# A change to a kernel

A Trainium2 kernel in raw Bass. Each change is traced through the code before it is run; then its result is given, and at the end why.

## The inputs

The reference program's inputs, by name, type and shape:

~~~text
x: float32 [8, 256, 320]
ctx_768: float32 [8, 77, 192]
L0_xattn_Wq: float32 [320, 320]
L0_xattn_Wk: float32 [192, 320]
L0_xattn_Wv: float32 [192, 320]
L0_xattn_Wq_ca: float32 [4, 320]
L0_xattn_Wk_ca: float32 [192, 320]
L0_xattn_Wv_ca: float32 [192, 320]
L0_xattn_Wout: float32 [320, 320]
L0_xattn_b_out: float32 [320]
L1_xattn_Wq: float32 [320, 320]
L1_xattn_Wk: float32 [192, 320]
L1_xattn_Wv: float32 [192, 320]
L1_xattn_Wo: float32 [320, 320]
L1_xattn_bo: float32 [320]
~~~

## The kernel

This version passes the check below. Parts that the changes do not touch are left out, as marked.

~~~python
import concourse.bass as bass
from concourse import mybir
from contextlib import ExitStack
import numpy as np
B, SQ, H = 8, 256, 320
CTX, CAD, T = 77, 192, 4
QT = SQ // 128
CK = CAD // 2
XG = [112, 112, 96]
HEADS0, D0, KEYS0 = 8, 40, CTX - T
HG0 = [3, 3, 2]
G0 = [h * D0 for h in HG0]
HEADS1, D1, KEYS1 = 20, 16, CTX
HG1 = [7, 7, 6]
TILES0 = [2, 2, 2]
TILES1 = [5, 5, 4]
T0, T1 = sum(TILES0), sum(TILES1)
V0C, V1C = 3 * D0 + 3, 7 * D1 + 7
CCOL = HEADS0 * CAD
NC = CCOL // 128
PAIRS = HEADS0 // 2
HT = HEADS0 * T
SCALE0, SCALE1 = float(D0) ** -0.5, float(D1) ** -0.5
JOBS_A, JOBS_B = 32, 24
USES_A, USES_B = JOBS_A // 4, JOBS_B // 4
A_Q01, A_Q2G, A_CS, A_SM, A_M, A_ST, A_CT, A_CU, A_U, A_S2, A_TR, A_EX, A_O = (
    0, 1, 2, 8, 11, 12, 15, 21, 23, 26, 27, 28, 29)
B_Q, B_SM, B_M, B_ST, B_U, B_O = 0, 2, 10, 12, 19, 22
def pieces(heads, keys):
    out = []
    for h in range(heads):
        k = 0
        while k < keys:
            tile, row = divmod(h * keys + k, 128)
            n = min(keys - k, 128 - row)
            out.append((h, k, n, tile, row))
            k += n
    return out
def offsets(sizes):
    return [sum(sizes[:i]) for i in range(len(sizes))]
TO0, TO1, HO0, HO1, GO0, XO = (offsets(s) for s in (TILES0, TILES1, HG0, HG1, G0, XG))
VT = [(o, min(128, B * CTX - o)) for o in range(0, B * CTX, 128)]
def v_pieces(keys):
    out = []
    for tile, (o, n) in enumerate(VT):
        for b in range(B):
            lo, hi = max(o, b * CTX), min(o + n, b * CTX + keys)
            if lo < hi:
                out.append((tile, lo - o, hi - lo, b, lo - b * CTX))
    return out
def v_loads(hg, keys, tiles):
    full = [n * keys // 128 for n in hg]
    rest = [n * keys % 128 for n in hg]
    out = [(128, g, 1, 0, full[g]) for g in range(3) if full[g] > 1] or [(128, 0, 3, 0, 1)]
    return out + [(rest[0], 0, 2, full[0], 1), (rest[2], 2, 1, full[2], 1)]
LOADS0, LOADS1 = v_loads(HG0, KEYS0, TILES0), v_loads(HG1, KEYS1, TILES1)
N_V0, N_V1 = 16 * len(LOADS0), 16 * len(LOADS1)
SMALL = {"ident": 128, "head0": 3, "head1": 7, "head8": 3 * HEADS0, "head96": HEADS0, "vhead0": T0 * 3, "vhead1": T1 * 7}
WIDE = {"wq0": H, "wca": 3 * HT, "wq1": H, "wo1": H, "b0": 1, "b1": 1}
# ... lines 60 to 95 left out
def xattn_kernel(nc, t):
    f32, f32r = mybir.dt.float32, mybir.dt.float32r
    ALU, ACT, AX = mybir.AluOpType, mybir.ActivationFunctionType, mybir.AxisListType.X
    es = ExitStack()
    with es:
        def sb(name, shape, dt=f32):
            return es.enter_context(nc.sbuf_tensor(name, shape, dt))
        def sem(name):
            return es.enter_context(nc.semaphore(name))
# ... lines 105 to 122 left out
        ca = sb("ca", [3 * HT, B, CAD], f32r)
# ... lines 124 to 139 left out
        v1 = sb("v1", [128, T1, V1C])
# ... lines 141 to 146 left out
        p0 = sb("p0", [128, T0, SQ])
        p1 = sb("p1", [128, T1, SQ])
        pc = sb("pc", [128, QT, CCOL])
        u0 = sb("u0", [V0C, 3, SQ])
        u1 = sb("u1", [120, 3, SQ])
# ... lines 152 to 155 left out
        rb0 = sb("rb0", [120, 3, SQ])
# ... lines 157 to 159 left out
        at1 = sb("at1", [112, 3, SQ])
        hsc = sb("hsc", [128, PAIRS, CAD])
        wk2b = sb("wk2b", [128, PAIRS, HT])
        s2t = sb("s2t", [HT, CAD])
        mx2 = sb("mx2", [96, 2 * HEADS0])
        sh2 = sb("sh2", [96, 2 * HEADS0, T])
        e2 = sb("e2", [96, 2 * HEADS0, T])
        sum2 = sb("sum2", [96, 2 * HEADS0])
        rc2 = sb("rc2", [96, 2 * HEADS0])
        p2 = sb("p2", [96, 2 * HEADS0, T])
        x1 = sb("x1", [112, 3, SQ])
        x1res = sb("x1res", [112, 3, SQ])
        outs = sb("outs", [112, 3, SQ])
        def inside(buf):
            return buf[0:CK, :, :].rearrange("p g q -> p (g q)")[:, 0:2 * H].rearrange("p (j n) -> p j n", j=2)
        wk0, wv0, wk1, wv1, wkca, wvca = (inside(x) for x in (rb0, outs, at1, rb1, x1, x1res))
        wq0t = p0[0:120, :, :].rearrange("p (g e) q -> p g (e q)", g=3)
        k2bd, v2bd = u0, u1
        ca_whole = p1[0:3 * HT, 7:13, :].rearrange("p a q -> p (a q)")
        v0stage = pc[:, :, :].rearrange("p a n -> p (a n)")[:, 0:5 * H].rearrange("p (a n) -> p a n", a=5)
        wk2 = p1[:, 0:4, :]
        v2w = p1[:, 4:7, :].rearrange("p a q -> p (a q)")[:, 0:2 * H].rearrange("p (a n) -> p a n", a=2)
        v1stage = p1[:, 7:14, :].rearrange("p a q -> p (a q)")[:, 0:5 * H].rearrange("p (a n) -> p a n", a=5)
        bank = [es.enter_context(nc.psum_tensor(f"bank{i}", [128, 512], f32)) for i in range(8)]
        def dram(name, shape, dt=f32):
            return nc.dram_tensor(name, shape, dt, kind="Internal").ap()
        sel_d = [dram("sel0_scratch", (3, T0 * 128)), dram("sel1_scratch", (7, T1 * 128))]
        v0_d = dram("v0_scratch", (B, HEADS0, KEYS0, D0))
        v1_d = dram("v1_scratch", (B, HEADS1, KEYS1, D1))
        wk2_d = dram("wk2_scratch", (B, 128, PAIRS, HT))
        v2w_d = dram("v2w_scratch", (B, HT, H))
        mtc_d = dram("mtc_scratch", (NC, 128))
        den0_d, r0_d = dram("den0_scratch", (HEADS0, SQ)), dram("rec0_scratch", (HEADS0, SQ))
# ... lines 193 to 199 left out
        ca_in, small_in, wide_in, wo0_in, expand_in, vones_in = (
            sem(n) for n in ("ca_loaded", "small_loaded", "wide_loaded", "wo0_loaded", "expand_loaded", "value_ones_loaded"))
# ... lines 202 to 207 left out
        ca_split = sem("ca_split")
# ... lines 209 to 211 left out
        v2w_stored, wk2_stored = sem("v2w_stored"), sem("wk2_stored")
# ... lines 213 to 229 left out
        def at(b, n, k):
            return b * n + k
        def wait(eng, s, b, n, k):
            v = at(b, n, k)
            if not isinstance(v, int) or v > 0:
                eng.wait_ge(s, v)
        def a_free(pe, b, j):
            wait(pe, free_a[j % 4], b, USES_A, j // 4)
        def a_full(eng, b, j):
            wait(eng, full_a[j % 4], b, USES_A, j // 4 + 1)
        def a_full_before(eng, b, j):
            wait(eng, full_a[j % 4], b, USES_A, j // 4 + 1 - USES_A)
        def a_drained(eng, b, *jobs):
            for j in jobs:
                wait(eng, free_a[j % 4], b, USES_A, j // 4 + 1)
        def b_drained(eng, b, *jobs):
            for j in jobs:
                wait(eng, free_b[j % 4], b, USES_B, j // 4 + 1)
        def b_free(pe, b, j):
            wait(pe, free_b[j % 4], b, USES_B, j // 4)
        def b_full(eng, b, j):
            wait(eng, full_b[j % 4], b, USES_B, j // 4 + 1)
        def bank_a(j):
            return bank[j % 4]
        def bank_b(j):
            return bank[4 + j % 4]
        S_K0, S_V0, S_CA, S_K1, S_WK2, S_V2W, S_V1 = offsets([6, 5, 2, 6, 2, 2, 5])
        SETUP = S_V1 + 5
        HALVES = [(g, half) for g in range(3) for half in range(2)]
        def setup_bank(job):
            return bank[4 + job % 4]
        def setup_drained(eng, job):
            if S_K0 <= job < S_K0 + 6:
                eng.wait_ge(setup_k_split, job - S_K0 + 1)
            elif S_K1 <= job < S_K1 + 6:
                eng.wait_ge(setup_k_split, 6 + job - S_K1 + 1)
            else:
                eng.wait_ge(setup_copied, job + 1 - 6 * (1 if job < S_K1 else 2))
        TILE_GROUP0 = [(g, tile) for g in range(3) for tile in range(TILES0[g])]
        TILE_GROUP1 = [(g, tile) for g in range(3) for tile in range(TILES1[g])]
        def schedule(eng, body):
            body(0, True, False, False, True)
            body(1, True, True, False, True)
            with eng.Fori(2, B - 1) as b:
                body(b, True, True, True, True)
            body(B - 1, True, True, True, False)
            body(B, False, True, True, False)
            body(B + 1, False, False, True, False)
        block = es.enter_context(nc.Block())
        @block.sync
        def _(sp):
            def load_xt(b):
                sp.dma_start(xt[:, :, :], t["xt"][b]).then_inc(xt_in, 16)
            def load_xres(b):
                sp.dma_start(xres[:, :, :], t["xt"][b]).then_inc(xres_in, 16)
            def load_xkeys(b):
                sp.dma_start(xkeys[:, :, :, 0:D0].rearrange("p k h d -> p (k h) d"), t["x"][b].rearrange("p (a d) -> p a d", d=D0))\
                    .then_inc(xkeys_in, 16)
            def load_v2w(b):
                sp.dma_start(wo0[96:128, 2, :], v2w_d[b, :, :]).then_inc(v2w_in, 16)
            def load_wk2(b):
                sp.dma_start(wk2b[:, :, :], wk2_d[b, :, :, :]).then_inc(wk2b_in, 16)
            def load_v(layer, b):
                src, dst, loads, ho, to, keys, done = (
                    (v0_d, v0c, LOADS0, HO0, TO0, KEYS0, v0c_in), (v1_d, v1c, LOADS1, HO1, TO1, KEYS1, v1c_in))[layer]
                rows_of = src[b].rearrange("h k d -> (h k) d")
                for rows, g, groups, tile, tiles in loads:
                    o = ho[g] * keys + tile * 128
                    if groups > 1:
                        step = (ho[g + 1] - ho[g]) * keys
                        part = bass.AP(rows_of.tensor, rows_of.offset + o * rows_of.ap[0][0],
                                       [[rows_of.ap[0][0], rows], [step * rows_of.ap[0][0], groups], rows_of.ap[1]])
                        to_step = to[g + 1] - to[g]
                        a = to[g] + tile
                        sp.dma_start(dst[0:rows, a:a + to_step * (groups - 1) + 1:to_step, :], part).then_inc(done, 16)
                    else:
                        part = rows_of[o:o + rows * tiles, :].rearrange("(a p) d -> p a d", p=rows)
                        sp.dma_start(dst[0:rows, to[g] + tile:to[g] + tile + tiles, :], part).then_inc(done, 16)
            sp.dma_start(enc[:, :, :, :].rearrange("p j b k -> p j (b k)"), t["enc"].rearrange("(j p) n -> p j n", p=CK)).then_inc(kv0_in, 16)
            for w, name, done in ((wk0, "wk0", kv0_in), (wv0, "wv0", kv0_in)):
                sp.dma_start(w, t[name].rearrange("(j p) n -> p j n", p=CK)).then_inc(done, 16)
            sp.dma_start(wide[:, :, :], t["wide"]).then_inc(wide_in, 16)
            load_xt(0)
            sp.dma_start(ca_whole, t["ca"]).then_inc(ca_in, 16)
            sp.dma_start(small[:, :], t["small"]).then_inc(small_in, 16)
            for part, name in zip(sel_d, ("sel0", "sel1")):
                sp.dma_start(part, t[name]).then_inc(sel_copied, 16)
            for w, name, done in ((wkca, "wkca", kvca_in), (wvca, "wvca", kvca_in), (wk1, "wk1", kv1_in), (wv1, "wv1", kv1_in)):
                sp.dma_start(w, t[name].rearrange("(j p) n -> p j n", p=CK)).then_inc(done, 16)
            sp.dma_start(wq0t, t["wq0t"]).then_inc(wq0t_in, 16)
            sp.dma_start(wo0[:, :, :], t["wo0"]).then_inc(wo0_in, 16)
            sp.dma_start(v0[:, :, :].rearrange("p a c -> p (a c)"), t["vone0"]).then_inc(vones_in, 16)
            sp.dma_start(v1[:, :, :].rearrange("p a c -> p (a c)"), t["vone1"]).then_inc(vones_in, 16)
            sp.wait_ge(init_dve, 1)
            load_xkeys(0)
            sp.wait_ge(init_pool, 1)
            sp.wait_ge(sel_copied, 32)
            sp.dma_start(k0hi[120:123, :].bitcast(f32), sel_d[0]).then_inc(sel_ready, 16)
            sp.dma_start(k1hi[112:119, :].bitcast(f32), sel_d[1]).then_inc(sel_ready, 16)
            sp.dma_start(expand[:, :, :].rearrange("p a q -> p (a q)"), t["expand"]).then_inc(expand_in, 16)
            load_xres(0)
            def store_v(stage, dst, keys, first_job, done):
                for tile, row, n, b, k in v_pieces(keys):
                    setup_drained(sp, first_job + tile)
                    sp.dma_start(dst[b, :, k:k + n, :].rearrange("h k d -> k h d"),
                                 stage[row:row + n, tile, :].rearrange("k (h d) -> k h d", d=dst.shape[3])).then_inc(done, 16)
                sp.wait_ge(done, 16 * len(v_pieces(keys)))
            store_v(v0stage, v0_d, KEYS0, S_V0, v0_stored)
            load_v(0, 0)
            def body(b, do_a, do_b, do_c, more_a):
# ... lines 340 to 348 left out
                    wait(sp, mtc_st, b, 16, 16)
                    sp.dma_start(cast[96:97, :].bitcast(f32), mtc_d.rearrange("j c -> (j c)").unsqueeze(0)).then_inc(mtc_placed, 16)
                if do_c:
                    b_drained(sp, b - 2, B_O, B_O + 1)
                    sp.dma_start(t["out"][b - 2], outs[:, :, :]).then_inc(out_stored, 16)
                if do_a:
                    if more_a:
                        wait(sp, v0_ready, b, 1, 1)
                        load_v(0, b + 1)
                    if isinstance(b, int) and b == 0:
                        setup_drained(sp, S_V2W + 1)
                        for p in range(PAIRS):
                            sp.dma_start(wk2_d[:, :, p, :].rearrange("b r n -> r b n"), wk2[:, p, :].rearrange("r (b n) -> r b n", b=B))\
                                .then_inc(wk2_stored, 16)
                        sp.dma_start(v2w_d.rearrange("(j b) r n -> (b r) j n", j=2), v2w).then_inc(v2w_stored, 16)
                if do_b:
                    b_drained(sp, b - 1, B_M, B_M + 1)
                    sp.dma_start(q1hi[112:119, :, :].bitcast(f32), mt1[:, :, :].bitcast(f32)).then_inc(mt1_placed, 16)
                if do_a:
                    a_drained(sp, b, A_CU, A_CU + 1)
                    for odd in range(2):
                        sp.dma_start(denc_d[odd], uc[64 * odd + D0:64 * odd + D0 + 1, :, :]).then_inc(denc_st, 16)
                    wait(sp, denc_st, b, 32, 32)
                    sp.dma_start(denc[:, :], denc_d.rearrange("o p c -> (o p c)").rearrange("(r n) -> r n", r=128)).then_inc(denc_in, 16)
                    a_drained(sp, b, A_U + 2)
                    sp.dma_start(den0_d[0:6, :].rearrange("(g h) q -> h g q", g=2), u0[120:123, 0:2, :]).then_inc(den0_st, 16)
                    sp.dma_start(den0_d[6:8, :], u0[G0[2]:G0[2] + HG0[2], 2, :]).then_inc(den0_st, 16)
                    wait(sp, recc_ready, b, 1, 1)
                    sp.dma_start(rc_d.rearrange("o p c -> (o p c)").rearrange("(r n) -> r n", r=128), recc[:, :]).then_inc(recc_st, 16)
                    wait(sp, den0_st, b, 32, 32)
                    sp.dma_start(den0[:, :], den0_d.rearrange("h q -> (h q)").rearrange("(r n) -> r n", r=128)).then_inc(den0_in, 16)
                    wait(sp, recc_st, b, 16, 16)
                    for odd in range(2):
                        sp.dma_start(rbc[64 * odd:64 * odd + D0, :, :],
                                     rc_d[odd].unsqueeze(0).to_broadcast([D0, PAIRS, CAD])).then_inc(rbc_in, 16)
                    wait(sp, rec0_ready, b, 1, 1)
                    sp.dma_start(r0_d.rearrange("h q -> (h q)").rearrange("(r n) -> r n", r=128), rec0[:, :]).then_inc(rec0_st, 16)
                    wait(sp, rec0_st, b, 16, 16)
                    for g in range(3):
                        sp.dma_start(rb0[0:G0[g], g, :], r0_d[HO0[g]:HO0[g] + HG0[g], :].unsqueeze(1)
                                     .to_broadcast([HG0[g], D0, SQ])).then_inc(rb0_in, 16)
                    if isinstance(b, int) and b == 0:
                        sp.wait_ge(wk2_stored, 16 * PAIRS)
                        load_wk2(0)
                        sp.wait_ge(v2w_stored, 16)
                        load_v2w(0)
                    if more_a:
                        load_xkeys(b + 1)
                    if isinstance(b, int) and b == 0:
                        store_v(v1stage, v1_d, KEYS1, S_V1, v1_stored)
                    wait(sp, v1_ready, b, 1, 0)
                    load_v(1, b)
                if do_b:
                    b_drained(sp, b - 1, B_U + 2)
                    sp.dma_start(den1_d[0:14, :].rearrange("(g h) q -> h g q", g=2), u1[112:119, 0:2, :]).then_inc(den1_st, 16)
                    sp.dma_start(den1_d[14:20, :], u1[96:102, 2, :]).then_inc(den1_st, 16)
                    wait(sp, den1_st, b - 1, 32, 32)
                    sp.dma_start(den1[:, :], den1_d.rearrange("h q -> (h q)").rearrange("(r n) -> r n", r=128)).then_inc(den1_in, 16)
# ... lines 407 to 420 left out
        def _(pe):
            mm, tr = nc.tensor.matmul, nc.tensor.transpose
            def setup_free_bank(job):
                if job >= 4:
                    setup_drained(pe, job - 4)
                return setup_bank(job)
            def setup_k(w, keys, rows, offs, job):
                for g, half in HALVES:
                    ps = setup_free_bank(job)
                    for j in range(2):
                        last = mm(ps[0:rows[g], 0:4 * keys], w[:, j, offs[g]:offs[g] + rows[g]],
                                  enc[:, j, 4 * half:4 * half + 4, 0:keys], start=j == 0, stop=j == 1)
                    last.then_inc(setup_full, 1)
                    job += 1
            def setup_v(w, job):
                flat = enc[:, :, :, :].rearrange("p j b k -> p j (b k)")
                for o, n in VT:
                    ps = setup_free_bank(job)
                    for j in range(2):
                        last = mm(ps[0:n, 0:H], flat[:, j, o:o + n], w[:, j, :], start=j == 0, stop=j == 1)
                    last.then_inc(setup_full, 1)
                    job += 1
            def setup_ca():
                pe.wait_ge(kvca_in, 32)
                for job, w in ((S_CA, wkca), (S_CA + 1, wvca)):
                    ps = setup_free_bank(job)
                    for g in range(3):
                        for j in range(2):
                            last = mm(ps[0:G0[g], g * B * T:(g + 1) * B * T], w[:, j, GO0[g]:GO0[g] + G0[g]],
                                      enc[:, j, :, KEYS0:CTX], start=j == 0, stop=j == 1)
                    last.then_inc(setup_full, 1)
            def setup_ca_products():
                pe.wait_ge(kv2_masked, 6)
                pe.wait_ge(wq0t_in, 16)
                for half in range(PAIRS // 2):
                    ps = setup_free_bank(S_WK2 + half)
                    for e in range(2):
                        p = 2 * half + e
                        for g in range(3):
                            last = mm(ps[:, e * B * HT:(e + 1) * B * HT], wq0t[0:G0[g], g, p * 128:(p + 1) * 128],
                                      k2bd[0:G0[g], g, :], start=g == 0, stop=g == 2)
                    last.then_inc(setup_full, 1)
                pe.wait_ge(wo0_in, 16)
                for half in range(2):
                    ps = setup_free_bank(S_V2W + half)
                    for g in range(3):
                        last = mm(ps[:, 0:H], v2bd[0:G0[g], g, 128 * half:128 * (half + 1)], wo0[0:G0[g], g, :],
                                  start=g == 0, stop=g == 2)
                    last.then_inc(setup_full, 1)
            pe.wait_ge(kv0_in, 48)
            setup_k(wk0, KEYS0, G0, GO0, S_K0)
            setup_v(wv0, S_V0)
            pe.wait_ge(wide_in, 16)
            def body(b, do_a, do_b, do_c, more_a):
                def q1_projection(i):
                    if i == 0:
                        a_drained(pe, b - 1, A_O, A_O + 1, A_O + 2)
                        if isinstance(b, int) and b == 1:
                            for job in range(SETUP - 4, SETUP):
                                setup_drained(pe, job)
                    b_free(pe, b - 1, B_Q + i)
                    for e, m in enumerate(((0, 1), (2,))[i]):
                        for g in range(3):
                            last = mm(bank_b(B_Q + i)[0:XG[m], e * SQ:(e + 1) * SQ], wq1[0:XG[g], g, XO[m]:XO[m] + XG[m]],
                                      x1[0:XG[g], g, :], start=g == 0, stop=g == 2)
                    last.then_inc(full_b[(B_Q + i) % 4], 1)
                def output_projection(i):
                    if i == 0:
                        wait(pe, at1_ready, b - 2, 2, 2)
                    b_free(pe, b - 2, B_O + i)
                    for e, m in enumerate(((0, 1), (2,))[i]):
                        for g in range(3):
                            last = mm(bank_b(B_O + i)[0:XG[m], e * SQ:(e + 1) * SQ], wo1[0:XG[g], g, XO[m]:XO[m] + XG[m]],
                                      at1[0:XG[g], g, :], start=g == 0, stop=g == 2)
                    last.then_inc(full_b[(B_O + i) % 4], 1)
                def layer1_values(g):
                    b_drained(pe, b - 1, *range(B_ST + TO1[g] // 2, B_ST + (TO1[g] + TILES1[g] + 1) // 2))
                    b_free(pe, b - 1, B_U + g)
                    rows = HG1[g] * (D1 + 1)
                    for tile in range(TILES1[g]):
                        last = mm(bank_b(B_U + g)[0:rows, 0:SQ], v1[:, TO1[g] + tile, 0:rows], p1[:, TO1[g] + tile, :],
                                  start=tile == 0, stop=tile == TILES1[g] - 1)
                    last.then_inc(full_b[(B_U + g) % 4], 1)
                def layer1_maxima(q):
                    if q == 0:
                        wait(pe, q1hi_ready, b - 1, 2, 2)
                        wait(pe, k1_ready, b - 1, 1, 1)
                    for i, parts in enumerate((((0, 0, 308, 0),), ((0, 308, 232, 0), (1, 308, 232, 232)), ((1, 0, 308, 0),), ((2, 0, 462, 0),))):
                        job = B_SM + 4 * q + i
                        b_free(pe, b - 1, job)
                        for g, k, cols, c in parts:
                            last = mm(bank_b(job)[:, c:c + cols], q1hi[0:XG[g], g, q * 128:(q + 1) * 128],
                                      k1hi[0:XG[g], 128 * TO1[g] + k:128 * TO1[g] + k + cols], start=True, stop=True)
                        last.then_inc(full_b[job % 4], 1)
                def ca_maxima(first, last_):
                    if first == 0:
                        wait(pe, cast_ready, b, 1, 1)
                        a_drained(pe, b, A_Q2G)
                    for i in range(first, last_):
                        a_free(pe, b, A_CS + i)
                        for e in range(2):
                            c = (2 * i + e) * 128
                            last = mm(bank_a(A_CS + i)[:, e * SQ:(e + 1) * SQ], cast[0:96, c:c + 128], gst[0:96, :], start=True, stop=True)
                        last.then_inc(full_a[(A_CS + i) % 4], 1)
# ... lines 525 to 544 left out
                if do_a:
# ... lines 546 to 548 left out
                    if isinstance(b, int) and b == 0:
                        pe.wait_ge(init_pool, 1)
                        pe.wait_ge(init_dve, 1)
                        pe.wait_ge(small_in, 16)
                    wait(pe, k0_ready, b, 1, 1)
                    for i in range(3):
# ... lines 555 to 567 left out
                    for q in range(QT):
                        tr(bank_a(A_M)[0:HEADS0, q * 128:(q + 1) * 128], negm0[:, q, :], ident[:, :])
                    tr(bank_a(A_M)[0:NC, SQ:SQ + 128], negmc[:, :], ident[:, :]).then_inc(full_a[A_M % 4], 1)
                if do_c:
                    output_projection(1)
                if isinstance(b, int) and b == 0:
                    setup_ca()
                    pe.wait_ge(kv1_in, 32)
                    setup_k(wk1, KEYS1, XG, XO, S_K1)
                    setup_ca_products()
                if do_b:
                    layer1_maxima(0)
                    layer1_maxima(1)
                if do_a:
                    a_drained(pe, b, A_Q01, A_Q2G)
                    wait(pe, mt0_placed, b, 48, 48)
                    if isinstance(b, int) and b == 0:
                        pe.wait_ge(sel_ready, 32)
                    for i in range(3):
# ... lines 587 to 622 left out
                if do_a:
                    wait(pe, v0_ready, b, 1, 1)
                    for g in range(3):
                        a_drained(pe, b, A_ST + g)
                        a_free(pe, b, A_U + g)
                        rows = G0[g] + HG0[g]
                        for tile in range(2):
                            last = mm(bank_a(A_U + g)[0:rows, 0:SQ], v0[:, 2 * g + tile, 0:rows], p0[:, 2 * g + tile, :],
                                      start=tile == 0, stop=tile == 1)
                        last.then_inc(full_a[(A_U + g) % 4], 1)
                if isinstance(b, int) and b == 0:
                    setup_v(wv1, S_V1)
                if do_b:
                    b_drained(pe, b - 1, B_Q, B_Q + 1)
                    wait(pe, mt1_placed, b - 1, 16, 16)
                    for i in range(T1 // 2):
                        b_free(pe, b - 1, B_ST + i)
                        for e in range(2):
                            tile = 2 * i + e
                            g = TILE_GROUP1[tile][0]
                            ps = bank_b(B_ST + i)[:, e * SQ:(e + 1) * SQ]
# ... lines 644 to 687 left out
        def _(act):
            def copy(out, in_):
                return nc.scalar.activation(out, in_, ACT.Copy)
            def setup_copy(job, *pairs):
                act.wait_ge(setup_full, job + 1)
                for dst, src in pairs:
                    last = copy(dst, src)
                last.then_inc(setup_copied, 1)
            def setup_v(stage, job):
                for tile, (_, n) in enumerate(VT):
                    setup_copy(job + tile, (stage[0:n, tile, :], setup_bank(job + tile)[0:n, 0:H]))
            setup_v(v0stage, S_V0)
            def body(b, do_a, do_b, do_c, more_a):
                if do_a:
                    a_full(act, b, A_Q01)
                    copy(q0hi[0:120, 0:2, :], bank_a(A_Q01)[0:120, :].rearrange("p (g q) -> p g q", q=SQ)).then_inc(q0hi_ready, 1)
                if isinstance(b, int) and b == 0:
                    for job, kt in ((S_CA, k2t), (S_CA + 1, v2t)):
                        setup_copy(job, *((kt[0:G0[g], g, :], setup_bank(job)[0:G0[g], g * B * T:(g + 1) * B * T]) for g in range(3)))
                    act.wait_ge(v0_stored, 16 * len(v_pieces(KEYS0)))
                if do_b:
                    for i in range(2):
                        b_full(act, b - 1, B_Q + i)
                        dst, src = ((q1hi[0:112, 0:2, :], bank_b(B_Q)[0:112, :].rearrange("p (g q) -> p g q", q=SQ)),
                                    (q1hi[0:96, 2, :], bank_b(B_Q + 1)[0:96, 0:SQ]))[i]
                        copy(dst, src).then_inc(q1hi_ready, 1)
                if do_a:
                    if isinstance(b, int) and b == 0:
                        act.wait_ge(ca_split, 2)
                        for half in range(2):
                            setup_copy(S_WK2 + half, (wk2[:, 2 * half:2 * half + 2, :].rearrange("p a n -> p (a n)"), setup_bank(S_WK2 + half)[:, :]))
                        for half in range(2):
                            setup_copy(S_V2W + half, (v2w[:, half, :], setup_bank(S_V2W + half)[:, 0:H]))
                    for i in range(3):
                        a_full(act, b, A_ST + i)
                        nc.scalar.activation(p0[:, 2 * i:2 * i + 2, :].rearrange("p a q -> p (a q)"), bank_a(A_ST + i)[:, :], ACT.Exp, scale=SCALE0)\
                            .then_inc(free_a[(A_ST + i) % 4], 1)
                    for c in range(3):
                        for k in range(QT):
                            job = A_CT + 2 * c + k
                            a_full(act, b, job)
                            nc.scalar.activation(pc[:, k, c * 512:(c + 1) * 512], bank_a(job)[:, :], ACT.Exp, scale=SCALE0)\
                                .then_inc(free_a[job % 4], 1)
                    wait(act, hsc_ready, b, 1, 0)
                    for i in range(2):
                        a_full(act, b, A_CU + i)
                        copy(uc[:, 2 * i:2 * i + 2, :].rearrange("p e c -> p (e c)"), bank_a(A_CU + i)[:, 0:2 * CAD])\
                            .then_inc(free_a[(A_CU + i) % 4], 1)
                    wait(act, at0_ready, b, 2, 0)
                    for g in range(3):
                        a_full(act, b, A_U + g)
                        rows = G0[g] + HG0[g]
                        copy(u0[0:rows, g, :], bank_a(A_U + g)[0:rows, 0:SQ]).then_inc(free_a[(A_U + g) % 4], 1)
                if isinstance(b, int) and b == 0:
                    setup_v(v1stage, S_V1)
                if isinstance(b, int) and b == 1:
                    act.wait_ge(wk2_stored, 16 * PAIRS)
                    act.wait_ge(v2w_stored, 16)
                    act.wait_ge(v1_stored, 16 * len(v_pieces(KEYS1)))
                if do_b:
                    for i in range(T1 // 2):
                        b_full(act, b - 1, B_ST + i)
                        nc.scalar.activation(p1[:, 2 * i:2 * i + 2, :].rearrange("p a q -> p (a q)"), bank_b(B_ST + i)[:, :], ACT.Exp, scale=SCALE1)\
                            .then_inc(free_b[(B_ST + i) % 4], 1)
                if do_a:
                    a_full(act, b, A_S2)
                    copy(s2t[:, :], bank_a(A_S2)[0:HT, 0:CAD]).then_inc(free_a[A_S2 % 4], 1)
                    a_drained(act, b, A_TR)
                    nc.scalar.activation(e2[:, :, :], sh2[:, :, :], ACT.Exp, scale=SCALE0).then_inc(e2_ready, 1)
                if do_b:
                    wait(act, at1_ready, b - 1, 2, 0)
                    for g in range(3):
                        b_full(act, b - 1, B_U + g)
                        rows = HG1[g] * (D1 + 1)
                        copy(u1[0:rows, g, :], bank_b(B_U + g)[0:rows, 0:SQ]).then_inc(free_b[(B_U + g) % 4], 1)
            schedule(act, body)
        @block.vector
        def _(dve):
            tt, cp = nc.vector.tensor_tensor, nc.vector.tensor_copy
            nc.vector.memset(xkeys[:, :, :, :].rearrange("p k h d -> p (k h d)"), 0.0).then_inc(dve_init_step, 1)
            nc.vector.memset(q0lo[:, 2, :].bitcast(f32), 0.0)
            nc.vector.memset(q1hi[96:119, 2, :].bitcast(f32), 0.0)
            nc.vector.memset(negm1[:, :, 20:21], 0.0)
            nc.vector.memset(q0hi[:, 2, :].bitcast(f32), 0.0)
            nc.vector.memset(at0[:, 2, :], 0.0)
            nc.vector.memset(outs[96:112, 2, :], 0.0)
            nc.vector.memset(rbc[:, :, :].rearrange("p a c -> p (a c)"), 1.0)
            nc.vector.memset(gst[96:97, :].bitcast(f32), 1.0)
            nc.vector.memset(v0c[:, :, :], 0.0)
            nc.vector.memset(v1c[:, :, :], 0.0)
            dve.wait_ge(dve_init_step, 1)
            nc.vector.memset(xkeys[:, :, :, D0:D0 + 1].rearrange("p k h d -> p (k h) d"), 1.0).then_inc(init_dve, 1)
            dve.wait_ge(ca_in, 16)
            flat = ca[:, :, :].rearrange("p b c -> p (b c)")
            cp(flat, ca_whole).then_inc(ca_split, 1)
            dve.wait_ge(ca_split, 1)
            tt(flat[64:96, :], ca_whole[64:96, :], flat[64:96, :].bitcast(f32), ALU.subtract).then_inc(ca_split, 1)
            dve.wait_ge(small_in, 16)
            dve.wait_ge(wide_in, 16)
            def split_k(hi, lo, keys, rows, first, done):
                for i, (g, half) in enumerate(HALVES):
                    dve.wait_ge(setup_full, first + i + 1)
                    part = hi[0:rows[g], g, 4 * half:4 * half + 4, :].rearrange("p b k -> p (b k)")
                    rest = lo[0:rows[g], g, 4 * half:4 * half + 4, :].rearrange("p b k -> p (b k)")
                    ps = setup_bank(first + i)[0:rows[g], 0:4 * keys]
                    cp(part, ps).then_inc(k_hi_step, 1)
                    dve.wait_ge(k_hi_step, done + i + 1)
                    tt(rest, ps, part.bitcast(f32), ALU.subtract).then_inc(setup_k_split, 1)
            split_k(kt0hi, kt0lo, KEYS0, G0, S_K0, 0)
            def mask_kv2():
                setup_drained(dve, S_CA + 1)
                for src, dst in ((k2t, k2bd), (v2t, v2bd)):
                    for g in range(3):
                        r = G0[g]
                        tt(dst[0:r, g, :].rearrange("p (b h t) -> p b h t", b=B, h=HEADS0),
                           src[0:r, g, :].rearrange("p (b t) -> p b t", t=T).unsqueeze(2).to_broadcast([r, B, HEADS0, T]),
                           head8[0:r, g, :].unsqueeze(1).unsqueeze(3).to_broadcast([r, B, HEADS0, T]), ALU.mult).then_inc(kv2_masked, 1)
            def body(b, do_a, do_b, do_c, more_a):
                def ca_maxima(first, last_):
                    for i in range(first, last_):
                        a_full(dve, b, A_CS + i)
                        nc.vector.tensor_reduce(out=negmc[:, 2 * i:2 * i + 2], in_=bank_a(A_CS + i)[:, :].rearrange("p (e k) -> p e k", e=2),
                                                axis=AX, op=ALU.max, negate=True).then_inc(free_a[(A_CS + i) % 4], 1)
                def layer1_maxima(q):
                    for i in range(4):
                        job = B_SM + 4 * q + i
                        b_full(dve, b - 1, job)
                        ps = bank_b(job)
                        if i == 1:
                            dst = negm1[:, q, 0:14].rearrange("p (g h) -> p g h", g=2)[:, :, 4:7]
                            src = ps[:, 0:464].rearrange("p (g k) -> p g k", g=2)[:, :, 0:231].rearrange("p g (h k) -> p g h k", k=KEYS1)
                        else:
                            h, n = ((0, 4), None, (7, 4), (14, 6))[i]
                            dst = negm1[:, q, h:h + n]
                            src = ps[:, 0:n * KEYS1].rearrange("p (h k) -> p h k", k=KEYS1)
                        nc.vector.tensor_reduce(out=dst, in_=src, axis=AX, op=ALU.max, negate=True)\
                            .then_inc(free_b[job % 4], 1)
                if do_a:
                    a_full(dve, b, A_Q2G)
                    ps = bank_a(A_Q2G)
                    cp(q0hi[0:G0[2], 2, :], ps[0:G0[2], 0:SQ]).then_inc(q0hi2_ready, 1)
                    cp(gst[0:96, :], ps[0:96, SQ:2 * SQ]).then_inc(g_hi, 1)
                    wait(dve, q0hi2_ready, b, 1, 1)
                    tt(q0lo[0:G0[2], 2, :], ps[0:G0[2], 0:SQ], q0hi[0:G0[2], 2, :].bitcast(f32), ALU.subtract)
# ... lines 832 to 835 left out
                    tt(q0lo[:, 0:2, :], bank_a(A_Q01)[0:120, :].rearrange("p (g q) -> p g q", q=SQ), q0hi[0:120, 0:2, :].bitcast(f32),
                       ALU.subtract).then_inc(free_a[A_Q01 % 4], 1)
                if do_a:
                    ca_maxima(0, 3)
                if do_c:
                    wait(dve, rb1_in, b - 2, 48, 48)
                    tt(at1[:, 0:2, :], u1[0:112, 0:2, :], rb1[:, 0:2, :], ALU.mult).then_inc(at1_ready, 1)
                    tt(at1[0:96, 2, :], u1[0:96, 2, :], rb1[0:96, 2, :], ALU.mult).then_inc(at1_ready, 1)
                if do_a:
                    ca_maxima(3, NC // 2)
# ... lines 846 to 857 left out
                if do_b:
                    for i, (r, gs) in enumerate(((112, slice(0, 2)), (96, slice(2, 3)))):
                        wait(dve, q1hi_ready, b - 1, 2, i + 1)
                        n = (gs.stop - gs.start) * SQ
                        tt(q1lo[0:r, gs, :], bank_b(B_Q + i)[0:r, 0:n].rearrange("p (g q) -> p g q", q=SQ),
                           q1hi[0:r, gs, :].bitcast(f32), ALU.subtract).then_inc(free_b[(B_Q + i) % 4], 1)
                if do_a:
                    a_full(dve, b, A_M)
                    cp(mtc[:, :], bank_a(A_M)[0:NC, SQ:SQ + 128]).then_inc(mtc_ready, 1)
                    cp(mt0[0:HEADS0, :], bank_a(A_M)[0:HEADS0, 0:SQ]).then_inc(free_a[A_M % 4], 1)
                if isinstance(b, int) and b == 0:
                    mask_kv2()
# ... lines 870 to 890 left out
                if do_a:
                    wait(dve, den0_in, b, 16, 16)
                    nc.vector.reciprocal(rec0[:, :], den0[:, :]).then_inc(rec0_ready, 1)
                    wait(dve, rbc_in, b, 32, 32)
                    tt(hsc[:, :, :], uc[:, :, :], rbc[:, :, :], ALU.mult).then_inc(hsc_ready, 1)
                    wait(dve, rb0_in, b, 48, 48)
                    tt(at0[0:120, 0:2, :], u0[0:120, 0:2, :], rb0[:, 0:2, :], ALU.mult).then_inc(at0_ready, 1)
                    tt(at0[0:80, 2, :], u0[0:80, 2, :], rb0[0:80, 2, :], ALU.mult).then_inc(at0_ready, 1)
                    a_full(dve, b, A_TR)
                    s2 = bank_a(A_TR)[0:96, 0:2 * HT].rearrange("p (h t) -> p h t", t=T)
# ... lines 901 to 908 left out
                    wait(dve, soft2, b, 3, 3)
                    tt(p2[:, :, :], e2[:, :, :], rc2[:, :].unsqueeze(2).to_broadcast([96, 2 * HEADS0, T]), ALU.mult).then_inc(p2_ready, 1)
                    a_full(dve, b, A_EX)
                    cp(at0[96:128, 2, :], bank_a(A_EX)[96:128, 0:SQ]).then_inc(free_a[A_EX % 4], 1)
                if do_b:
                    wait(dve, den1_in, b - 1, 16, 16)
# ... lines 915 to 926 left out
        def _(pool):
            for buf in (k0lo, k0hi, k1lo, k1hi):
                last = nc.gpsimd.memset(buf[:, :].bitcast(f32), 0.0)
            last.then_inc(init_pool, 1)
            pool.wait_ge(init_pool, 1)
            pool.wait_ge(small_in, 16)
            pool.wait_ge(ca_split, 2)
            def build_cast(b):
                nc.gpsimd.tensor_tensor(cast[0:96, :].rearrange("p (h c) -> p h c", c=CAD),
                                        (ca[:, b, :] if isinstance(b, int) else ca[:, bass.ds(b, 1), :].rearrange("p o c -> p (o c)"))
                                        .bitcast(f32).unsqueeze(1).to_broadcast([96, HEADS0, CAD]),
                                        head96[0:96, :].unsqueeze(2).to_broadcast([96, HEADS0, CAD]), ALU.mult).then_inc(cast_ready, 1)
            def build_v(layer, b):
                vc, mask, v, hg, to, tiles, d, ready, loaded, count = (
                    (v0c, vhead0, v0, HG0, TO0, TILES0, D0, v0_ready, v0c_in, N_V0),
                    (v1c, vhead1, v1, HG1, TO1, TILES1, D1, v1_ready, v1c_in, N_V1))[layer]
                wait(pool, loaded, b, count, count)
                for g in range(3):
                    a, n, h = to[g], tiles[g], hg[g]
                    last = nc.gpsimd.tensor_tensor(
                        v[:, a:a + n, 0:h * d].rearrange("p a (h d) -> p a h d", d=d),
                        vc[:, a:a + n, :].unsqueeze(2).to_broadcast([128, n, h, d]),
                        mask[:, a:a + n, 0:h].unsqueeze(3).to_broadcast([128, n, h, d]), ALU.mult)
                last.then_inc(ready, 1)
            def build_k(layer, b):
                hi, lo, mask, khi, klo, hg, rows, to, keys, ready = (
                    (kt0hi, kt0lo, head0, k0hi, k0lo, HG0, G0, TO0, KEYS0, k0_ready),
                    (kt1hi, kt1lo, head1, k1hi, k1lo, HG1, XG, TO1, KEYS1, k1_ready))[layer]
                for kt, dst in ((hi, khi), (lo, klo)):
                    for g in range(3):
                        r, h, o = rows[g], hg[g], 128 * to[g]
                        last = nc.gpsimd.tensor_tensor(
                            dst[0:r, o:o + h * keys].rearrange("p (h k) -> p h k", k=keys),
                            kt[0:r, g, b, :].bitcast(f32).unsqueeze(1).to_broadcast([r, h, keys]),
                            mask[0:r, 0:h].unsqueeze(2).to_broadcast([r, h, keys]), ALU.mult)
                last.then_inc(ready, 1)
            build_cast(0)
            setup_drained(pool, S_K0 + 5)
            build_k(0, 0)
            pool.wait_ge(vones_in, 32)
            build_v(0, 0)
            def body(b, do_a, do_b, do_c, more_a):
                if do_b:
                    if isinstance(b, int) and b == 1:
                        setup_drained(pool, S_K1 + 5)
                    else:
                        b_full(pool, b - 2, B_ST + T1 // 2 - 1)
                    build_k(1, b - 1)
                    if not isinstance(b, int) or b > 1:
                        b_full(pool, b - 2, B_U + 2)
                    build_v(1, b - 1)
                    if do_c:
                        b_drained(pool, b - 2, B_O, B_O + 1)
                    a_drained(pool, b - 1, A_O, A_O + 1, A_O + 2)
                    for g in range(3):
                        r = XG[g]
                        last = nc.gpsimd.tensor_tensor(x1res[0:r, g, :], x1[0:r, g, :],
                                                       bias1[0:r, g:g + 1].to_broadcast([r, SQ]), ALU.add)
                    last.then_inc(x1res_ready, 1)
                if do_a and more_a:
                    a_full(pool, b, A_CT + 5)
                    build_cast(b + 1)
                    a_full(pool, b, A_ST + 2)
                    build_k(0, b + 1)
                    a_full(pool, b, A_U + 2)
                    build_v(0, b + 1)
            schedule(pool, body)
_OUT = (B, 112, 3, SQ)
def kernel(**inputs):
# ... lines 996 to 1000 left out
    wq0t = np.zeros((H, PAIRS, 2, 64), np.float32)
# ... lines 1002 to 1005 left out
    def groups(w, sizes, rows):
        out = np.zeros((rows, 3, w.shape[1]), np.float32)
        for g, o in enumerate(offsets(sizes)):
            out[0:sizes[g], g] = w[o:o + sizes[g]]
        return out
# ... lines 1011 to 1026 left out
    for name, v in arrays.items():
        feed["in_" + name] = np.ascontiguousarray(v)
        t[name] = nc.dram_tensor("in_" + name, v.shape, f32, kind="ExternalInput").ap()
    t["out"] = nc.dram_tensor("out_t", _OUT, f32, kind="ExternalOutput").ap()
# ... lines 1031 to 1035 left out
~~~

## The check

Each version is built for the chip and then run in the instruction-level simulator with its race detector on. The run must end, and the outputs must be finite and agree with the reference within bounds. A version can fail by a data race, a semaphore race, a deadlock, NaN or inf, wrong values, a read of memory that it has not written, or a refusal by the build. The simulator fills memory that was never written with NaN and refuses most reads of bytes that still belong to an earlier tile.

## Change 1, to the kernel above

~~~diff
--- before.py
+++ after.py
@@ -173,8 +173,8 @@
         def inside(buf):
             return buf[0:CK, :, :].rearrange("p g q -> p (g q)")[:, 0:2 * H].rearrange("p (j n) -> p j n", j=2)
         wk0, wv0, wk1, wv1, wkca, wvca = (inside(x) for x in (rb0, outs, at1, rb1, x1, x1res))
-        wq0t = p0[0:120, :, :].rearrange("p (g e) q -> p g (e q)", g=3)
-        k2bd, v2bd = u0, u1
+        wq0t = v1[0:120, :, :].rearrange("p a c -> p (a c)")[:, 0:3 * PAIRS * 128].rearrange("p (g n) -> p g n", g=3)
+        k2bd, v2bd = rb0, u1
         ca_whole = p1[0:3 * HT, 7:13, :].rearrange("p a q -> p (a q)")
         v0stage = pc[:, :, :].rearrange("p a n -> p (a n)")[:, 0:5 * H].rearrange("p (a n) -> p a n", a=5)
         wk2 = p1[:, 0:4, :]
@@ -319,7 +319,6 @@
             sp.dma_start(wq0t, t["wq0t"]).then_inc(wq0t_in, 16)
             sp.dma_start(wo0[:, :, :], t["wo0"]).then_inc(wo0_in, 16)
             sp.dma_start(v0[:, :, :].rearrange("p a c -> p (a c)"), t["vone0"]).then_inc(vones_in, 16)
-            sp.dma_start(v1[:, :, :].rearrange("p a c -> p (a c)"), t["vone1"]).then_inc(vones_in, 16)
             sp.wait_ge(init_dve, 1)
             load_xkeys(0)
             sp.wait_ge(init_pool, 1)
@@ -355,12 +354,6 @@
                     if more_a:
                         wait(sp, v0_ready, b, 1, 1)
                         load_v(0, b + 1)
-                    if isinstance(b, int) and b == 0:
-                        setup_drained(sp, S_V2W + 1)
-                        for p in range(PAIRS):
-                            sp.dma_start(wk2_d[:, :, p, :].rearrange("b r n -> r b n"), wk2[:, p, :].rearrange("r (b n) -> r b n", b=B))\
-                                .then_inc(wk2_stored, 16)
-                        sp.dma_start(v2w_d.rearrange("(j b) r n -> (b r) j n", j=2), v2w).then_inc(v2w_stored, 16)
                 if do_b:
                     b_drained(sp, b - 1, B_M, B_M + 1)
                     sp.dma_start(q1hi[112:119, :, :].bitcast(f32), mt1[:, :, :].bitcast(f32)).then_inc(mt1_placed, 16)
@@ -381,6 +374,14 @@
                     for odd in range(2):
                         sp.dma_start(rbc[64 * odd:64 * odd + D0, :, :],
                                      rc_d[odd].unsqueeze(0).to_broadcast([D0, PAIRS, CAD])).then_inc(rbc_in, 16)
+                    if isinstance(b, int) and b == 0:
+                        setup_drained(sp, S_WK2 + 1)
+                        for p in range(PAIRS):
+                            sp.dma_start(wk2_d[:, :, p, :].rearrange("b r n -> r b n"), wk2[:, p, :].rearrange("r (b n) -> r b n", b=B))\
+                                .then_inc(wk2_stored, 16)
+                        sp.dma_start(v1[:, :, :].rearrange("p a c -> p (a c)"), t["vone1"]).then_inc(vones_in, 16)
+                        setup_drained(sp, S_V2W + 1)
+                        sp.dma_start(v2w_d.rearrange("(j b) r n -> (b r) j n", j=2), v2w).then_inc(v2w_stored, 16)
                     wait(sp, rec0_ready, b, 1, 1)
                     sp.dma_start(r0_d.rearrange("h q -> (h q)").rearrange("(r n) -> r n", r=128), rec0[:, :]).then_inc(rec0_st, 16)
                     wait(sp, rec0_st, b, 16, 16)
@@ -574,7 +575,6 @@
                     setup_ca()
                     pe.wait_ge(kv1_in, 32)
                     setup_k(wk1, KEYS1, XG, XO, S_K1)
-                    setup_ca_products()
                 if do_b:
                     layer1_maxima(0)
                     layer1_maxima(1)
@@ -631,6 +631,7 @@
                                       start=tile == 0, stop=tile == 1)
                         last.then_inc(full_a[(A_U + g) % 4], 1)
                 if isinstance(b, int) and b == 0:
+                    setup_ca_products()
                     setup_v(wv1, S_V1)
                 if do_b:
                     b_drained(pe, b - 1, B_Q, B_Q + 1)
@@ -712,12 +713,6 @@
                                     (q1hi[0:96, 2, :], bank_b(B_Q + 1)[0:96, 0:SQ]))[i]
                         copy(dst, src).then_inc(q1hi_ready, 1)
                 if do_a:
-                    if isinstance(b, int) and b == 0:
-                        act.wait_ge(ca_split, 2)
-                        for half in range(2):
-                            setup_copy(S_WK2 + half, (wk2[:, 2 * half:2 * half + 2, :].rearrange("p a n -> p (a n)"), setup_bank(S_WK2 + half)[:, :]))
-                        for half in range(2):
-                            setup_copy(S_V2W + half, (v2w[:, half, :], setup_bank(S_V2W + half)[:, 0:H]))
                     for i in range(3):
                         a_full(act, b, A_ST + i)
                         nc.scalar.activation(p0[:, 2 * i:2 * i + 2, :].rearrange("p a q -> p (a q)"), bank_a(A_ST + i)[:, :], ACT.Exp, scale=SCALE0)\
@@ -739,6 +734,11 @@
                         rows = G0[g] + HG0[g]
                         copy(u0[0:rows, g, :], bank_a(A_U + g)[0:rows, 0:SQ]).then_inc(free_a[(A_U + g) % 4], 1)
                 if isinstance(b, int) and b == 0:
+                    act.wait_ge(ca_split, 2)
+                    for half in range(2):
+                        setup_copy(S_WK2 + half, (wk2[:, 2 * half:2 * half + 2, :].rearrange("p a n -> p (a n)"), setup_bank(S_WK2 + half)[:, :]))
+                    for half in range(2):
+                        setup_copy(S_V2W + half, (v2w[:, half, :], setup_bank(S_V2W + half)[:, 0:H]))
                     setup_v(v1stage, S_V1)
                 if isinstance(b, int) and b == 1:
                     act.wait_ge(wk2_stored, 16 * PAIRS)
@@ -777,13 +777,6 @@
             nc.vector.memset(v1c[:, :, :], 0.0)
             dve.wait_ge(dve_init_step, 1)
             nc.vector.memset(xkeys[:, :, :, D0:D0 + 1].rearrange("p k h d -> p (k h) d"), 1.0).then_inc(init_dve, 1)
-            dve.wait_ge(ca_in, 16)
-            flat = ca[:, :, :].rearrange("p b c -> p (b c)")
-            cp(flat, ca_whole).then_inc(ca_split, 1)
-            dve.wait_ge(ca_split, 1)
-            tt(flat[64:96, :], ca_whole[64:96, :], flat[64:96, :].bitcast(f32), ALU.subtract).then_inc(ca_split, 1)
-            dve.wait_ge(small_in, 16)
-            dve.wait_ge(wide_in, 16)
             def split_k(hi, lo, keys, rows, first, done):
                 for i, (g, half) in enumerate(HALVES):
                     dve.wait_ge(setup_full, first + i + 1)
@@ -794,6 +787,13 @@
                     dve.wait_ge(k_hi_step, done + i + 1)
                     tt(rest, ps, part.bitcast(f32), ALU.subtract).then_inc(setup_k_split, 1)
             split_k(kt0hi, kt0lo, KEYS0, G0, S_K0, 0)
+            dve.wait_ge(ca_in, 16)
+            flat = ca[:, :, :].rearrange("p b c -> p (b c)")
+            cp(flat, ca_whole).then_inc(ca_split, 1)
+            dve.wait_ge(ca_split, 1)
+            tt(flat[64:96, :], ca_whole[64:96, :], flat[64:96, :].bitcast(f32), ALU.subtract).then_inc(ca_split, 1)
+            dve.wait_ge(small_in, 16)
+            dve.wait_ge(wide_in, 16)
             def mask_kv2():
                 setup_drained(dve, S_CA + 1)
                 for src, dst in ((k2t, k2bd), (v2t, v2bd)):
@@ -963,11 +963,12 @@
             build_cast(0)
             setup_drained(pool, S_K0 + 5)
             build_k(0, 0)
-            pool.wait_ge(vones_in, 32)
+            pool.wait_ge(vones_in, 16)
             build_v(0, 0)
             def body(b, do_a, do_b, do_c, more_a):
                 if do_b:
                     if isinstance(b, int) and b == 1:
+                        pool.wait_ge(vones_in, 32)
                         setup_drained(pool, S_K1 + 5)
                     else:
                         b_full(pool, b - 2, B_ST + T1 // 2 - 1)
~~~

### Trace

1. The hunks, in diff order.
   - `wq0t` moves from `p0` to the first 1536 columns of `v1`; `k2bd` moves from `u0` to `rb0`.
   - The `vone1` load into `v1` (`vones_in`) leaves the start of the SP queue.
   - The `wk2_d`/`v2w_d` stores leave their SP place after `load_v(0, b + 1)`.
   - They reappear after the `rbc` loads, with the `vone1` load between them and a new `setup_drained(sp, S_WK2 + 1)`.
   - PE `setup_ca_products()` moves from after `setup_k(wk1...)` to after the A_U matmuls.
   - The ACT copies of S_WK2 and S_V2W move from before A_ST to after the `u0` copies, with the `ca_split` wait.
   - The DVE `ca` split and the `small_in`/`wide_in` waits move after `split_k(kt0hi...)`.
   - Pool waits `vones_in` at 16 first, and at 32 when b == 1.

2. Shapes. `v1` is [128, 14, 119], so a partition holds 1666 elements; `wq0t` takes 3*4*128 = 1536 and becomes [120, 3, 512], as the `p0` view gave (6*256 = 1536, split by 3). PE reads `wq0t[0:G0[g], g, p*128:(p+1)*128]`, at most 120 rows and 512 columns. `k2bd` needs rows 0:120 of [., 3, 256], and `rb0` is [120, 3, SQ]. B*HEADS0*T = 256, so the mask view fits. Both operands stay fp32 in SBUF, contiguous within a partition. All of it fits, and no allocation grows.

3. Job numbers. S_K0=0, S_V0=6, S_CA=11, S_K1=13, S_WK2=19, S_V2W=21, S_V1=23, SETUP=28. `setup_drained` for 20 is `setup_copied` >= 9, and for 22 it is >= 11. ACT increments five times for V0, twice for CA, twice for WK2 and twice for V2W: 5+2+2 = 9, then 11. ACT still copies these in job order, so each wait means the named job.

4. Does writing `k2bd` into `rb0` race with `wk0`, also in `rb0`? `mask_kv2` begins with `setup_drained(dve, S_CA + 1)`, `setup_copied` >= 7. That copy waited `setup_full` >= 13, incremented by a PE matmul after all of `setup_k(wk0...)`. The Trainium skill's tensor engine page states that matmuls start and complete in program order, so every read of `wk0` is finished. The write comes after.

5. Does the real `rb0` load overwrite `k2bd` early? In body 0 the SP waits `setup_drained(sp, S_V2W + 1)` before `rec0_ready` and before the `rb0` DMAs. By then ACT has copied jobs 19 to 22 out, so the PE reads of `rb0` are done. At b >= 1 nothing uses `k2bd`. Ordered by the `setup_copied` value 11.

6. `v1` has three users. The `wq0t` DMA comes first; PE waits `wq0t_in` 16 and reads it in jobs 19 and 20. The `vone1` DMA overwrites all of `v1` after `setup_copied` >= 9, so after those reads and, through PE, after the first DMA landed. Then `build_v(1, 0)` writes the value columns once Pool has passed `pool.wait_ge(vones_in, 32)`. DVE's memsets touch `v1c`, not `v1`. The layer-1 reader's wait on `v1_ready` lies in lines left out and is not altered. The ones columns survive, because Pool writes only `0:h * d`.

7. Can `vones_in` >= 16 be met by the second DMA? `vone1` is issued after job 20, which PE runs after A_U. A_U is behind `wait(pe, v0_ready, b, 1, 1)`, met by `build_v(0, 0)`, which Pool issues after its wait at 16. So the second increment starts only after that wait passed on the `vone0` load alone. At 32 both have landed in full. No semaphore race here.

8. Removed ordering on ACT. Before, ACT had to see jobs 19 to 22 before writing `p0` (then `wq0t`) and `u0` (then `k2bd`). Now neither holds a weight. `pc` held `v0stage`; `act.wait_ge(v0_stored, ...)` is still ahead of the A_CT exponentials. `u1` still holds `v2bd`; ACT writes `u1` only from body 1 on, after its own copies of jobs 21 and 22. `wk2`, `v2w` and `v1stage` lie in disjoint ranges of `p1`: 0:4, 4:7, 7:14. `ca_whole` at 7:13 is overwritten by `v1stage` only after `act.wait_ge(ca_split, 2)`, which moved along. Exponentials into `p1` start in body 1 behind the three stored waits.

9. Could the new order close a wait cycle in body 0? PE reaches products after issuing A_U. They need `kv2_masked` 6 (DVE, earlier in its body, needing only ACT's CA copies), `wq0t_in`, `wo0_in`, and banks from jobs 15 to 18, drained by the DVE K1 split. That call is in lines left out; the old order needed it likewise, so the later place asks for nothing more. ACT reaches its copies after `u0`: `wait(act, at0_ready, b, 2, 0)` and `hsc_ready` are 0 at b=0 and emit nothing. Job 23 needs 19 drained, which ACT does without SP's moved waits or stores.

10. SP at that point: `den0` and `rbc` loads are already issued, so DVE can make `rec0` and `hsc`. DVE then waits `rb0_in` 48, which follows SP's wait for 22; PE and ACT complete 22 without DVE's `at0`. `load_wk2(0)` and `load_v2w(0)` follow their stores' full counts (64 and 16). The A_S2 job that would need `wk2b` lies in omitted PE lines; ACT's copy of it comes after all these. ACT at b=0 goes on to `setup_v(v1stage)`, fed by PE jobs 23 to 27, then A_S2. SP's `store_v(v1stage...)` needs only those. Pool's wait at 32 in body 1 needs only body-0 SP work. The chain runs one way.

11. DVE reorder. `split_k` for K0 needs `setup_full` 1 to 6 from PE, which needs `kv0_in` and its own drains; neither needs `ca_split`. Pool's `build_cast(0)` starts later, and still waits `ca_split` 2. The subtract keeps `dve.wait_ge(ca_split, 1)`, and its SBUF inputs both start at partition 64. `small_in` and `wide_in` still precede the body, where `head8` is first read. Only time shifts.

12. Bank conflicts: jobs 19 to 22 use banks 7, 4, 5, 6. Body 0 runs no B job, and A jobs use 0 to 3. Layer-1 PE work in body 1 begins with `setup_drained` of jobs 24 to 27. `wo0[96:128, 2, :]` is loaded after `v2w_stored`, and V2W reads rows 0:80 of group 2. No overlap.

13. Weighing. The riskiest new access is the `vone1` load over `wq0t` in `v1`; `setup_drained(sp, S_WK2 + 1)` closes it before, and `pool.wait_ge(vones_in, 32)` after. The `rb0` reuse is closed by the V2W drain. No fault follows from the printed lines; the remaining risk is in omitted PE and DVE lines of body 0. The forecast is a pass.

Verdict before the run: it passes the check (chance of passing: 88 in 100).

### Result

The version passed the check.

## Why change 1 passed

A near version failed with a data race:

~~~text
RaceCondition: Single-core race (core 0)
WRITE(u0) without proper synchronization with prior op READ(u0) which is PE instruction #129, but this WRITE is only synchronized with PE instructions through #121.
Prior Instruction I-700 :  PE Matmult out=[dt.float32@bank7_set+256:[[512, 128], [1, 256]]] in=[dt.float32@u0_set:[[768, 120], [1, 256]], dt.float32@v1_set+128:[[1666, 120], [1, 128]]] start_tensor_calc=True stop_tensor_calc=False tile_size=(128, 128) tile_position=(0, 0) 
[cut]
~~~

From that version to this one:

~~~diff
--- before.py
+++ after.py
@@ -175,5 +175,5 @@
         wk0, wv0, wk1, wv1, wkca, wvca = (inside(x) for x in (rb0, outs, at1, rb1, x1, x1res))
         wq0t = v1[0:120, :, :].rearrange("p a c -> p (a c)")[:, 0:3 * PAIRS * 128].rearrange("p (g n) -> p g n", g=3)
-        k2bd, v2bd = u0, u1
+        k2bd, v2bd = rb0, u1
         ca_whole = p1[0:3 * HT, 7:13, :].rearrange("p a q -> p (a q)")
         v0stage = pc[:, :, :].rearrange("p a n -> p (a n)")[:, 0:5 * H].rearrange("p (a n) -> p a n", a=5)
~~~

The riskiest point is the reuse of `k2bd`'s buffer once `setup_ca_products()` runs after the A_U matmuls. ACT's body-0 copy into `u0` waits only `a_full(act, b, A_U + g)`. PE raises that before the products, so nothing makes the copy wait for their reads.

The near version kept `k2bd, v2bd = u0, u1`. Its message names a WRITE of `u0` synchronized with PE only through #121, against the READ in #129. That read takes `u0_set` and `v1_set+128` into `bank7_set+256`, which is job 19 (4 + 19 % 4 = 7), e = 1, p = 1, g = 0. The message does not print the writing instruction; it is likely ACT's `copy(u0[0:rows, g, :], ...)`.

The only differing line moves `k2bd` to `rb0`. The real load of `rb0` sits on SP behind `setup_drained(sp, S_V2W + 1)`, that is `setup_copied` >= 11. ACT reaches 11 only after copying jobs 19 to 22 out, and so after PE's reads of `k2bd`. In the original kernel `u0` was safe because those ACT copies came before its own `u0` copies.

The rule, from the message, is that a compute engine's write must be synchronized past every earlier read of the same bytes by another engine. The pass is the simulator's; no chip run is shown.

The trace in hindsight. Steps 5 and 8 decided it. Step 8 saw that ACT lost its wait for jobs 19 to 22 before `u0`, and that `u0` no longer holds `k2bd`. Step 5 closed `rb0` with `setup_drained(sp, S_V2W + 1)`, recounted as 22 + 1 - 12 = 11. The last step ranked the `vone1` load over `wq0t` as riskiest; the near version's failure was on `u0` instead, which step 8 had covered.

Steps 6, 9 and 10 rested partly on left-out lines: the `v1_ready` wait, the DVE K1 split call and the PE A_S2 job. The pass settles, for the simulator, that those hide no race or deadlock.

To carry over. When reads of a borrowed buffer are moved later on one engine, check that the buffer's next writer waits on something raised after those reads, not on an earlier increment from the same engine.
